# Loading the stacked Q/K operands in two half-quad pieces, starting the score-maximum pass earlier, and re-timing the interleaved jobs

A Trainium2 kernel in raw Bass, reviewed for correctness before it was run.

## The reference

~~~python
import numpy as np
import jax
import jax.numpy as jnp
def _softmax(x, axis=-1):
    return jax.nn.softmax(x, axis=axis)
def _gelu(x):
    return jax.nn.gelu(x, approximate=True)
def _silu(x):
    return jax.nn.silu(x)
def _sigmoid(x):
    return jax.nn.sigmoid(x)
def _layernorm(x, axis=-1, eps=1e-05):
    m = jnp.mean(x, axis=axis, keepdims=True)
    v = jnp.var(x, axis=axis, keepdims=True)
    return (x - m) / jnp.sqrt(v + eps)
def _scatter_add(tgt, idx, src, axis=0):
    return tgt.at[idx].add(src)
def _segment_sum(src, seg, n):
    return jax.ops.segment_sum(src, seg, n)
kernel_name = 'mk_cond_seq_d1_seqx_r2_440f1b'
def setup_inputs(seed: int=0):
    np.random.seed(seed)
    _w = jnp.asarray
    def _rec_inputs():
        import jax
        import jax.numpy as jnp
        _rk = jax.random.key(seed)
        x = 1.648e-05 + 1 * jax.random.normal(jax.random.fold_in(_rk, 1), (8, 512, 576), jnp.float32)
        _lenS = 512 - jax.random.randint(jax.random.fold_in(_rk, 7), (8,), 0, max(1, 512 // 4) + 1, jnp.int32)
        _lenS2 = 512 - jax.random.randint(jax.random.fold_in(_rk, 8), (8,), 0, max(1, 512 // 4) + 1, jnp.int32)
        cond_1152 = 0.00914911 + 1.00357 * jax.random.normal(jax.random.fold_in(_rk, 11), (8, 576), jnp.float32)
        return (x, cond_1152)
    x, cond_1152 = _rec_inputs()
    def _L0_cond_setup():
        import math
        import jax, jax.numpy as jnp
        import numpy as np
        B, T, D = (8, 512, 576)
        H = 16
        E = 4
        EPS = 1e-06
        def _layer_norm(x):
            mu = jnp.mean(x, axis=-1, keepdims=True)
            var = jnp.mean(jnp.square(x - mu), axis=-1, keepdims=True)
            return (x - mu) * jax.lax.rsqrt(var + EPS)
        def _modulate(x, shift, scale):
            return x * (1.0 + scale) + shift
        def _attention(y, qkv_w, qkv_b, out_w, out_b):
            b, t, d = y.shape
            hd = d // H
            qkv = y @ qkv_w + qkv_b
            q, k, v = jnp.split(qkv, 3, axis=-1)
            q = q.reshape(b, t, H, hd).transpose(0, 2, 1, 3)
            k = k.reshape(b, t, H, hd).transpose(0, 2, 1, 3)
            v = v.reshape(b, t, H, hd).transpose(0, 2, 1, 3)
            scores = jnp.einsum('bhqd,bhkd->bhqk', q, k) / math.sqrt(hd)
            attn = jax.nn.softmax(scores, axis=-1)
            out = jnp.einsum('bhqk,bhkd->bhqd', attn, v)
            out = out.transpose(0, 2, 1, 3).reshape(b, t, d)
            return out @ out_w + out_b
        key = jax.random.key(seed)
        ks = jax.random.split(key, 12)
        std = 0.02
        return {'x': jax.random.normal(ks[0], (B, T, D), dtype=jnp.float32), 'c': jax.random.normal(ks[1], (B, D), dtype=jnp.float32), 'qkv_w': jax.random.normal(ks[2], (D, 3 * D), dtype=jnp.float32) * std, 'qkv_b': jnp.zeros((3 * D,), dtype=jnp.float32), 'out_w': jax.random.normal(ks[3], (D, D), dtype=jnp.float32) * std, 'out_b': jnp.zeros((D,), dtype=jnp.float32), 'w1': jax.random.normal(ks[4], (D, E * D), dtype=jnp.float32) * std, 'b1': jnp.zeros((E * D,), dtype=jnp.float32), 'w2': jax.random.normal(ks[5], (E * D, D), dtype=jnp.float32) * std, 'b2': jnp.zeros((D,), dtype=jnp.float32), 'ada_w': jax.random.normal(ks[6], (D, 6 * D), dtype=jnp.float32) * std, 'ada_b': jnp.zeros((6 * D,), dtype=jnp.float32)}
    _L0_cond_all = _L0_cond_setup()
    _L0_cond_in = {k: v for k, v in _L0_cond_all.items() if k in ('qkv_w', 'qkv_b', 'out_w', 'out_b', 'w1', 'b1', 'w2', 'b2', 'ada_w', 'ada_b')}
    del _L0_cond_all
    return {'x': x, 'cond_1152': cond_1152, 'L0_cond_qkv_w': _L0_cond_in['qkv_w'], 'L0_cond_qkv_b': _L0_cond_in['qkv_b'], 'L0_cond_out_w': _L0_cond_in['out_w'], 'L0_cond_out_b': _L0_cond_in['out_b'], 'L0_cond_w1': _L0_cond_in['w1'], 'L0_cond_b1': _L0_cond_in['b1'], 'L0_cond_w2': _L0_cond_in['w2'], 'L0_cond_b2': _L0_cond_in['b2'], 'L0_cond_ada_w': _L0_cond_in['ada_w'], 'L0_cond_ada_b': _L0_cond_in['ada_b']}
def reference(x, cond_1152, L0_cond_qkv_w, L0_cond_qkv_b, L0_cond_out_w, L0_cond_out_b, L0_cond_w1, L0_cond_b1, L0_cond_w2, L0_cond_b2, L0_cond_ada_w, L0_cond_ada_b):
    import jax
    import jax.numpy as jnp
    def _L0_cond_ref(x, c, qkv_w, qkv_b, out_w, out_b, w1, b1, w2, b2, ada_w, ada_b):
        import math
        import jax, jax.numpy as jnp
        import numpy as np
        B, T, D = (8, 512, 576)
        H = 16
        E = 4
        EPS = 1e-06
        def _layer_norm(x):
            mu = jnp.mean(x, axis=-1, keepdims=True)
            var = jnp.mean(jnp.square(x - mu), axis=-1, keepdims=True)
            return (x - mu) * jax.lax.rsqrt(var + EPS)
        def _modulate(x, shift, scale):
            return x * (1.0 + scale) + shift
        def _attention(y, qkv_w, qkv_b, out_w, out_b):
            b, t, d = y.shape
            hd = d // H
            qkv = y @ qkv_w + qkv_b
            q, k, v = jnp.split(qkv, 3, axis=-1)
            q = q.reshape(b, t, H, hd).transpose(0, 2, 1, 3)
            k = k.reshape(b, t, H, hd).transpose(0, 2, 1, 3)
            v = v.reshape(b, t, H, hd).transpose(0, 2, 1, 3)
            scores = jnp.einsum('bhqd,bhkd->bhqk', q, k) / math.sqrt(hd)
            attn = jax.nn.softmax(scores, axis=-1)
            out = jnp.einsum('bhqk,bhkd->bhqd', attn, v)
            out = out.transpose(0, 2, 1, 3).reshape(b, t, d)
            return out @ out_w + out_b
        mods = (jax.nn.silu(c) @ ada_w + ada_b)[:, None, :]
        m0, m1, m2, m3, m4, m5 = jnp.split(mods, 6, axis=-1)
        y = _modulate(_layer_norm(x), m0, m1)
        x = x + m2 * _attention(y, qkv_w, qkv_b, out_w, out_b)
        y = _modulate(_layer_norm(x), m3, m4)
        y = jax.nn.gelu(y @ w1 + b1, approximate=True)
        x = x + m5 * (y @ w2 + b2)
        return x
    x = _L0_cond_ref(x, cond_1152, L0_cond_qkv_w, L0_cond_qkv_b, L0_cond_out_w, L0_cond_out_b, L0_cond_w1, L0_cond_b1, L0_cond_w2, L0_cond_b2, L0_cond_ada_w, L0_cond_ada_b)
    return x
_drawn_inputs = setup_inputs
def setup_inputs(seed=0):
    import zlib
    import numpy as np
    out = dict(_drawn_inputs(seed))
    spreads = {'L0_cond_qkv_b': (0.0, 0.574),
     'L0_cond_out_b': (0.0, 0.1),
     'L0_cond_b1': (0.0, 0.452),
     'L0_cond_b2': (0.0, 0.286),
     'L0_cond_ada_b': (0.0, 0.1)}
    factors = {}
    for name, (base, spread) in spreads.items():
        noise = np.random.default_rng([zlib.crc32(name.encode()), seed]).standard_normal(out[name].shape)
        drawn = base * np.exp(spread * noise) if base else spread * noise
        out[name] = jnp.asarray(drawn.astype(out[name].dtype))
    for name, factor in factors.items():
        out[name] = (out[name] * factor).astype(out[name].dtype)
    return out
~~~

## The kernel before

This version passed the check below.

Parts that the change does not touch are left out, as marked.

~~~python
import concourse.bass as bass
from concourse import mybir
F32 = mybir.dt.float32
F32R = mybir.dt.float32r
ACT = mybir.ActivationFunctionType
ALU = mybir.AluOpType
AX_X = mybir.AxisListType.X
B, T, D = 8, 512, 576
H, HD = 16, 36
E = 4 * D
P = 128
EPS = 1e-6
NT = T // P
NK = 5
TAIL = D - 4 * P
DP = NK * P
NQ = 4
HQ = H // NQ
NC = 2 * D // P
QW = HQ * HD
UN = 2 * H
VW = 2 * HD + 1
MW = HD + 2
HALF = D // 2
NJ = E // P
YA = 256
YB = D - YA
T_BANK = (1, 0, 1, 0, 0)
SCALE = float(HD) ** -0.5
RAW = E
CHUNKS = {0: (0, 1, 2), 1: (3, 4), 2: (5, 6), 3: (7, 8)}
def v_count(uses, half, t):
    place = half * NT + t
    if uses.jobs is PROLOGUE:
        return place
    return uses.b * 2 * NT + place + (0 if place >= NT + 2 else 2 * NT)
def p_batch(uses, c):
    if uses.jobs is PROLOGUE:
        return 0
    return uses.b if c == NC - 1 else uses.b + 1
def slot_writes(b, c):
    return b * 16 * (5 - c % 2) + 16 * (c // 2) + 16
class Layout:
    def __init__(self, nc, base):
        self.nc, self.at = nc, base
    def tile(self, name, shape, dtype=F32):
        n = 4
        for s in shape[1:]:
            n *= s
        t = self.nc.alloc_sbuf_tensor_at(name, shape, dtype, offset=self.at)
        self.at += (n + 31) // 32 * 32
        return t
def f32(ap):
    return ap.bitcast(F32)
def unit_jobs(has_next):
    jobs = {unit: [] for unit in range(UN)}
    jobs[1], jobs[3], jobs[5] = [("P", NC - 1)], [("V", 1, 2)], [("V", 1, 3)]
    if has_next:
        jobs[10], jobs[11], jobs[12] = [("T", 0), ("T", 1)], [("T", 2), ("T", 3)], [("T", 4)]
        for c, unit in enumerate((14, 16, 19, 22, 25, 28, 30)):
            jobs[unit] = [("P", c)]
        for t, unit in enumerate((17, 20, 23, 26)):
            jobs[unit] = [("V", 0, t)]
    for q in range(NQ if has_next else NQ - 1):
        jobs[8 * q + 6].append(("M", (q + 1) % NQ))
    jobs["flush"] = [("P", 7), ("V", 1, 0), ("V", 1, 1)] if has_next else []
    for t in range(NT):
        jobs["flush"] += [("Y", t, 0), ("Y", t, 1)]
    return jobs
def in_order(jobs):
    return [j for k in list(range(UN)) + ["flush"] for j in jobs[k]]
PROLOGUE = ([("T", k) for k in range(NK)] + [("P", c) for c in range(NC - 1)]
            + [("V", 0, t) for t in range(NT)] + [("V", 1, 0), ("V", 1, 1), ("M", 0)])
JOBS = {True: unit_jobs(True), False: unit_jobs(False)}
N_BODY = len(in_order(JOBS[True]))
assert N_BODY % 2 == 0
SCORE_TILES = {2: (0, 1, 2), 3: (3, 4, 5), 4: (6, 7, 8), 5: (9, 10, 11, 12), 6: (13, 14, 15)}
N_SCORE = HQ * NT
class Uses:
    def __init__(self, first, jobs, b=0):
        self.first, self.jobs, self.b = first, jobs, b
    def full(self, job):
        return self.first + self.jobs.index(job) + 1
    def before(self, job):
        earlier = [j for j in self.jobs[:self.jobs.index(job)] if self.bank(j) == self.bank(job)]
        return earlier[-1] if earlier else None
    def bank(self, job):
        return (self.first + self.jobs.index(job)) % 2
def body_uses(b, has_next):
    return Uses(b * N_BODY + len(PROLOGUE), in_order(JOBS[has_next]), b)
def conditioned_block(nc, x, cond_t, wqk, bqk, wv, bv, wo, bo, w1, b1, w2, b2, ada_w, ada_b, out):
    base = (nc.sbuf_base + 63) // 64 * 64
    lay = Layout(nc, base)
    sem = nc.alloc_semaphore
    mods = nc.dram_tensor("mods", [6, B, D], F32, kind="Internal").ap()
    qk_scr = nc.dram_tensor("qk_scr", [B, 2, 2 * D, T], F32, kind="Internal").ap()
    x1 = nc.dram_tensor("x1", [B, T, D], F32, kind="Internal").ap()
    bias_o = nc.dram_tensor("bias_o", [D], F32, kind="Internal").ap()
    ident = lay.tile("ident", [P, P])
    stats = lay.tile("stats", [P, NT, 2, 6])
    moments = lay.tile("moments", [P, NT, 2])
    rstd = lay.tile("rstd", [P, NT])
    eps_half = lay.tile("eps_half", [P, 2, NT])
    modt = lay.tile("modt", [P, 2, NK])
    phase_base = lay.at
    nident = lay.tile("nident", [P, P])
    merge_f = lay.tile("merge_f", [VW, MW])
    merge = lay.tile("merge", [VW, MW], F32R)
    bqk_sb = lay.tile("bqk_sb", [P, NC])
    rowmax = lay.tile("rowmax", [P, NT, H])
    rden = lay.tile("rden", [P, 4, NT, 1])
    negmax = lay.tile("negmax", [HQ, 2, T], F32R)
    wqk_hi = lay.tile("wqk_hi", [P, NK, 2 * D], F32R)
    wqk_lo = lay.tile("wqk_lo", [P, NK - 1, 2 * D], F32R)
    wv_hi = lay.tile("wv_hi", [P, NK, D], F32R)
    wv_lo = lay.tile("wv_lo", [P, NK - 1, D], F32R)
    wo_hi = lay.tile("wo_hi", [P, NK, D], F32R)
    wo_lo = lay.tile("wo_lo", [P, NK - 1, D], F32R)
    y_hi = lay.tile("y_hi", [P, NK, T], F32R)
    y_lo = lay.tile("y_lo", [P, NK, T], F32R)
    y_tmp = lay.tile("y_tmp", [P, 2, T])
    dense = lay.tile("dense", [P, 2, 2, T], F32R)
    xt = lay.tile("xt", [P, NT, DP])
    attn = lay.tile("attn", [P, NT, DP])
    resid_tmp = lay.tile("resid_tmp", [P, D])
    c2_sb = lay.tile("c2_sb", [P, D])
    m2_sb = lay.tile("m2_sb", [P, D])
    pv_hi = lay.tile("pv_hi", [VW, 2, T], F32R)
    pv_at = lay.at
    pv_lo = lay.tile("pv_lo", [VW, 2, T], F32R)
    pv_end = lay.at
    lay.at = pv_at
    pv_f = lay.tile("pv_f", [VW, 2, T])
    assert lay.at == pv_end
    shared = lay.at
    qs = [lay.tile(f"qs{i}", [3 * HD + 2, HQ, T], F32R) for i in range(2)]
    ks = [lay.tile(f"ks{i}", [3 * HD + 2, HQ, T], F32R) for i in range(2)]
    v_sb = lay.tile("v_sb", [P, NT, H, VW], F32R)
    e_at = lay.at
    e_lo = lay.tile("e_lo", [P, 2, 2 * T], F32R)
    e_hi = lay.tile("e_hi", [P, 2, 2 * T], F32R)
    a_end = lay.at
    lay.at = e_at
    e_f = lay.tile("e_f", [P, 2, 2 * T])
    lay.at = e_at
    at_hi = lay.tile("at_hi", [P, 2, NK, P], F32R)
    at_lo = lay.tile("at_lo", [P, 2, NK, P], F32R)
    lay.at = shared
    raw = [lay.tile(f"raw{i}", [P, NK, D]) for i in range(4)]
    cond_sb = lay.tile("cond_sb", [P, NK, B])
    cond_e = lay.tile("cond_e", [P, NK, B])
    cond_s = lay.tile("cond_s", [P, NK, B])
    mod_row = lay.tile("mod_row", [B, 2, D])
    adab_sb = lay.tile("adab_sb", [B, 6, D])
    bv_sb = lay.tile("bv_sb", [P, NK])
    bo_row = lay.tile("bo_row", [1, D])
    assert lay.at <= a_end <= nc.sbuf_usable_end, (lay.at, a_end)
    lay.at = phase_base
    w1_hi = lay.tile("w1_hi", [P, NK, E], F32R)
    w1_lo = lay.tile("w1_lo", [P, NK - 1, E], F32R)
    w2_hi = lay.tile("w2_hi", [P, NJ, D], F32R)
    w2_lo = lay.tile("w2_lo", [P, NJ, D], F32R)
    b1_sb = lay.tile("b1_sb", [P, NJ])
    m5_sb = lay.tile("m5_sb", [P, D])
    c5_sb = lay.tile("c5_sb", [P, D])
    raw_at = lay.at
    z_hi = lay.tile("z_hi", [P, NK, T], F32R)
    z_lo = lay.tile("z_lo", [P, NK, T], F32R)
    g_f = lay.tile("g_f", [P, 2, T])
    h_hi = lay.tile("h_hi", [P, 2, T], F32R)
    h_lo = lay.tile("h_lo", [P, 2, T], F32R)
    xn = lay.tile("xn", [P, NT, DP])
    xr = lay.tile("xr", [P, NT, D])
    y_out = lay.tile("y_out", [P, D])
    b_end = lay.at
    lay.at = raw_at
    raw2 = [lay.tile(f"raw2_{i}", [P, RAW]) for i in range(3)]
    assert lay.at <= b_end <= nc.sbuf_usable_end, b_end
    mm = [nc.alloc_psum_tensor(f"mm{i}", [P, 512], F32) for i in range(2)]
    pv = [nc.alloc_psum_tensor(f"pv{i}", [P, 512], F32) for i in range(2)]
    sct = nc.alloc_psum_tensor("sct", [P, 2, 512], F32)
    scs = nc.alloc_psum_tensor("scs", [P, 2, 512], F32)
    y_pair = pv
    y_own = [sct[:, 0, :], sct[:, 1, :], scs[:, 0, :], scs[:, 1, :]]
    def at_psum(t, part):
        return scs[:, t % 2, :] if part == 0 else pv[t % 2][:, 0:P]
    s_const = sem("s_const")
# ... lines 188 to 215 left out
    p_done = sem("p_done")
    dense_out = [sem(f"dense_out{i}") for i in range(2)]
    vhi_done = sem("vhi_done")
    v_done = sem("v_done")
    stack_in = [sem(f"stack_in{i}") for i in range(2)]
    scs_full = sem("scs_full")
    scs_free = sem("scs_free")
    neg_hi = sem("neg_hi")
    neg_done = sem("neg_done")
    rows_in = [sem(f"rows_in{i}") for i in range(2)]
    sct_full = sem("sct_full")
    sct_free = sem("sct_free")
    ehi_done = sem("ehi_done")
# ... lines 229 to 240 left out
    x1_out = sem("x1_out")
    sp_steps = sem("sp_steps")
    a_over = sem("a_over")
    sems_b = {n: sem("b_" + n) for n in (
# ... lines 245 to 247 left out
    def gather_mod(eng, section, b, done):
# ... lines 249 to 253 left out
        eng.dma_start(modt[TAIL:P, :, 4:5], tail).then_inc(done, 16)
    def load_rows(eng, dst, src, done):
        eng.dma_start(dst[:, 0:4, :], src[0:4 * P, :].rearrange("(k p) n -> p k n", p=P)).then_inc(done, 16)
        eng.dma_start(dst[0:TAIL, 4, :], src[4 * P:D, :]).then_inc(done, 16)
        eng.dma_start(dst[TAIL:P, 4, :], src[4 * P:D, :]).then_inc(done, 16)
    slow = nc.allow_non_contiguous_dma(reason="a feature to a partition, 5 KB a batch")
    slow.__enter__()
    block = nc.Block()
    block.__enter__()
    @block.sync
    def _(sp):
        def write_chunk(b, c):
            sp.wait_ge(p_done, b * NC + c + 1)
            sp.dma_start(qk_scr[b, :, c * P:(c + 1) * P, :].rearrange("h p t -> p h t"),
                         f32(dense[:, c % 2, :, :])).then_inc(dense_out[c % 2], 16)
        def load_stack(b, q, units=None):
            for c in CHUNKS[q] if q == 0 else (CHUNKS[q][0] - 1,) + CHUNKS[q]:
                sp.wait_ge(dense_out[c % 2], slot_writes(b, c) + 16)
                sp.sem_inc(sp_steps, 1)
            if units is not None:
                sp.wait_ge(sct_full, units)
            par = q % 2
            for dst, first, parts in ((qs[par], 0, (0, 1, 0)), (ks[par], QW, (0, 0, 1))):
                at = 2 * QW * q + first
                for n, part in enumerate(parts):
                    sp.dma_start(f32(dst[n * HD:(n + 1) * HD, :, :]),
                                 qk_scr[b, part, at:at + QW, :].rearrange("(i r) t -> r i t", r=HD)
                                 ).then_inc(stack_in[par], 16)
        def load_neg(count, q):
            sp.wait_ge(neg_done, count)
            for n in range(2):
                sp.dma_start(f32(qs[q % 2][3 * HD + n:3 * HD + n + 1, :, :]), f32(negmax[:, n, :])
                             ).then_inc(rows_in[q % 2], 16)
        def load_x(b, done):
            for t in range(NT):
                sp.dma_start(xt[:, t, 0:D], x[b, t * P:(t + 1) * P, :]).then_inc(done, 16)
        for s in dense_out:
            sp.sem_inc(s, 16)
        sp.sem_inc(x1_out, 16)
        load_rows(sp, cond_sb, cond_t, s_small)
        for s in range(6):
# ... lines 295 to 304 left out
        for s in range(6):
# ... lines 306 to 309 left out
            if s == 1:
                for i in range(2):
                    sp.wait_ge(s_mod_out[i], 16)
                gather_mod(sp, 0, 0, modt_in)
        for i, w in enumerate((wv, wo)):
            sp.wait_ge(s_w_hi, i + 1)
            sp.wait_ge(s_w_lo, 2 * i + 2)
            load_rows(sp, raw[2 + i], w, s_rawk[2 + i])
        for i in range(2):
            sp.wait_ge(s_mod_out[i], 48)
        for c in range(3):
            write_chunk(0, c)
        sp.wait_ge(s_w_hi, 4)
        sp.wait_ge(s_w_lo, 8)
        sp.wait_ge(s_bo_done, 2)
        sp.dma_start(bias_o.rearrange("(o n) -> o n", o=1), bo_row[:, :]).then_inc(s_bo_out, 16)
        sp.wait_ge(s_bo_out, 16)
        sp.wait_ge(s_const, 12)
        load_stack(0, 0)
        for c in range(3, 5):
            write_chunk(0, c)
        load_stack(0, 1)
        for c in range(5, NC - 1):
            write_chunk(0, c)
        load_neg(1, 0)
        def body(b, has_next):
            if has_next:
                sp.wait_ge(x1_out, b * 64 + 16)
                load_x(b + 1, xn_in)
                sp.wait_ge(y_done, b * NK + NK)
                gather_mod(sp, 0, b + 1, modt_in)
            write_chunk(b, NC - 1)
            load_neg(b * NQ + 2, 1)
            load_stack(b, 2, b * UN + 8 + 1)
            if has_next:
                sp.wait_ge(mm_full, body_uses(b, has_next).full(("T", NK - 1)))
            sp.wait_ge(x1_out, b * 64 + 16)
            load_x(b, xr_in)
            sp.dma_start(m2_sb[:, :], mods[2, b].partition_broadcast(P)).then_inc(m2_in, 16)
            sp.dma_start(c2_sb[:, :], bias_o.partition_broadcast(P)).then_inc(m2_in, 16)
            if has_next:
                write_chunk(b + 1, 0)
            load_neg(b * NQ + 3, 2)
            load_stack(b, 3, b * UN + 16 + 1)
            if has_next:
                for c in (1, 2, 3):
                    write_chunk(b + 1, c)
            load_neg(b * NQ + 4, 3)
            if has_next:
                load_stack(b + 1, 0, b * UN + 24 + 1)
                for c in (4, 5, 6):
                    write_chunk(b + 1, c)
                load_neg(b * NQ + 5, 0)
                load_stack(b + 1, 1, b * UN + UN + 1)
                write_chunk(b + 1, 7)
            for t in range(NT):
                sp.wait_ge(r_add, b * NT + t + 2)
                sp.dma_start(x1[b, t * P:(t + 1) * P, :], xt[:, t, 0:D]).then_inc(x1_out, 16)
        with sp.Fori(0, B - 1) as b:
            body(b, True)
        body(B - 1, False)
        sp.wait_ge(x1_out, 64 * B + 16)
        s = sems_b
        sp.wait_ge(a_over, 4)
        sp.dma_start(b1_sb[:, :], b1).then_inc(s["small"], 16)
        for n in range(10):
# ... lines 376 to 379 left out
            if n < 4:
                sp.dma_start(slot[:, :], w1[n * P:(n + 1) * P, :]).then_inc(done, 16)
            elif n == 4:
                sp.dma_start(slot[0:TAIL, :], w1[4 * P:D, :]).then_inc(done, 16)
                sp.dma_start(slot[TAIL:P, :], w1[4 * P:D, :]).then_inc(done, 16)
            else:
                j = 4 * (n - 5)
                m = min(4, NJ - j)
# ... lines 388 to 396 left out
        def body_b(b, has_next):
# ... lines 398 to 405 left out
            for t in range(NT):
                sp.wait_ge(s["o_add"], b * NT + t + 2)
                sp.dma_start(out[b, t * P:(t + 1) * P, :], xr[:, t, :]).then_inc(s["out"], 16)
        sp.sem_inc(s["out"], 16)
        with sp.Fori(0, B - 1) as b:
            body_b(b, True)
# ... lines 412 to 414 left out
    def _(pool):
        def inverse_deviation(count, var_sem, done):
# ... lines 417 to 419 left out
            pool.tensor_tensor(rstd[:, :], rstd[:, :], eps_half[:, 1, :], ALU.pow).then_inc(done, 1)
        for n, (m, v) in enumerate(((ident[:, :], 0.0), (nident[:, :], 0.0), (merge_f[:, :], 0.0),
                                    (eps_half[:, 0, :], EPS), (eps_half[:, 1, :], -0.5))):
            if n:
                pool.wait_ge(s_const, n)
            pool.memset(m, v).then_inc(s_const, 1)
        for n, (m, fill) in enumerate(((ident, 1.0), (nident, -1.0))):
            pool.wait_ge(s_const, 5 + n)
            pool.affine_select(out=m[:, :], in_=m[:, :], compare_op=ALU.not_equal, fill=fill,
                               base=0, pattern=[[-1, P]], channel_multiplier=1).then_inc(s_const, 1)
        pool.wait_ge(s_const, 7)
        pool.affine_select(out=merge_f[:, 0:HD], in_=merge_f[:, 0:HD], compare_op=ALU.not_equal, fill=1.0,
                           base=0, pattern=[[-1, HD]], channel_multiplier=1).then_inc(s_const, 1)
        pool.wait_ge(s_const, 8)
        pool.affine_select(out=merge_f[:, :], in_=merge_f[:, :], compare_op=ALU.not_equal, fill=1.0,
                           base=-HD, pattern=[[-1, MW]], channel_multiplier=1).then_inc(s_const, 1)
        inverse_deviation(1, var_done, rstd_done)
        pool.wait_ge(s_w_hi, 4)
# ... lines 438 to 442 left out
        for i in range(2):
            pool.wait_ge(s_const, 10 + i)
            pool.memset(f32(ks[i][96:3 * HD + 2, :, :]), 1.0).then_inc(s_const, 1)
        pool.wait_ge(s_const, 12)
        pool.memset(f32(v_sb[:, :, :, VW - 1:VW]), 1.0).then_inc(s_const, 1)
# ... lines 448 to 488 left out
    def _(act):
        def chunk_hi(b, c, uses):
            act.wait_ge(mm_full, uses.full(("P", c)))
            act.wait_ge(dense_out[c % 2], slot_writes(b, c))
            act.activation(dense[:, c % 2, 0, :], mm[uses.bank(("P", c))][:, :], ACT.Identity,
                           bias=bqk_sb[:, c:c + 1]).then_inc(p_hi, 1)
        def v_high(half, t, uses):
            act.wait_ge(mm_full, uses.full(("V", half, t)))
            hd = H // 2
            act.activation(v_sb[:, t, half * hd:(half + 1) * hd, 0:HD],
                           mm[uses.bank(("V", half, t))][:, 0:HALF].rearrange("p (h d) -> p h d", d=HD),
                           ACT.Copy).then_inc(vhi_done, 1)
        def modulate(b, k, uses):
# ... lines 502 to 511 left out
        act.activation(cond_e[:, :, :], cond_sb[:, :, :], ACT.Exp, scale=-1.0).then_inc(s_cond, 1)
        for n, (dst, col) in enumerate(((wqk_hi, 0), (wqk_hi, D), (wv_hi, 0), (wo_hi, 0))):
            act.wait_ge(s_rawk[n], 48)
            act.activation(dst[:, :, col:col + D], raw[2 + n % 2][:, :, :], ACT.Copy).then_inc(s_w_hi, 1)
        act.wait_ge(s_const, 9)
        act.activation(merge[:, :], merge_f[:, :], ACT.Copy).then_inc(s_const, 1)
# ... lines 518 to 525 left out
        act.activation(negmax[:, 0, :], mm[pro.bank(("M", 0))][0:HQ, :], ACT.Copy).then_inc(neg_hi, 1)
        act.sem_inc(sct_free, 1)
        def head_out(b, h):
            act.wait_ge(pv_done, b * UN + 2 * h + 4)
            if h >= 2:
                act.wait_ge(o_full, b * H + h - 1)
            act.activation(pv_f[:, h % 2, :], pv[h % 2][0:VW, :], ACT.Copy)
            act.activation(pv_hi[:, h % 2, :], pv[h % 2][0:VW, :], ACT.Copy).then_inc(pvhi_done, 1)
        def body(b, has_next):
            uses = body_uses(b, has_next)
            for unit in range(UN):
                n = b * UN + unit
                act.wait_ge(sct_full, n + 2)
                act.wait_ge(pv_done, n + 1)
                act.activation(e_f[:, unit % 2, :].rearrange("p (k t) -> p k t", k=2), sct[:, :, :],
                               ACT.Exp, scale=SCALE).then_inc(sct_free, 1)
                act.wait_ge(sct_free, n + 2)
                act.activation(e_hi[:, unit % 2, :], e_f[:, unit % 2, :], ACT.Copy).then_inc(ehi_done, 1)
                for job in JOBS[has_next][unit]:
                    if job[0] == "P":
                        chunk_hi(p_batch(uses, job[1]), job[1], uses)
                    elif job[0] == "V":
                        v_high(job[1], job[2], uses)
                    elif job[0] == "T":
                        modulate(b + 1, job[1], uses)
                if unit % 2 == 0 and unit >= 2:
                    head_out(b, unit // 2 - 1)
                for job in JOBS[has_next][unit]:
                    if job[0] == "M":
                        q = job[1]
                        act.wait_ge(mm_full, uses.full(job))
                        before = (q - 1) % NQ
                        act.wait_ge(rows_in[before % 2], b * 64 + 32 * (before // 2) + 32)
                        act.activation(negmax[:, 0, :], mm[uses.bank(job)][0:HQ, :], ACT.Copy).then_inc(neg_hi, 1)
            head_out(b, H - 1)
            if has_next:
                chunk_hi(b + 1, 7, uses)
                v_high(1, 0, uses)
            for t in range(NT):
                if t == 2 and has_next:
                    v_high(1, 1, uses)
                for n, (lo, hi) in enumerate(((0, 4), (4, 5))):
                    act.wait_ge(x_full, b * 2 * NT + 2 * t + n + 1)
                    if t >= 2 and n == 0:
                        act.wait_ge(mm_full, uses.full(("Y", t - 2, 1)))
                    act.activation(at_hi[:, t % 2, lo:hi, :], at_psum(t, n).rearrange("p (k t) -> p k t", t=P),
                                   ACT.Copy).then_inc(at_hi_done, 1)
# ... lines 573 to 575 left out
        act.wait_ge(at_hi_done, 2 * NT * B)
        act.sem_inc(a_over, 1)
        s = sems_b
        for n in range(10):
            act.wait_ge(s_rawk[n % 3], 48 + 16 * (n // 3 + 1) + (16 if n % 3 == 1 and n >= 4 else 0))
            if n < 5:
                dst, src = w1_hi[:, n, :], raw2[n % 3][:, :]
            else:
                j = 4 * (n - 5)
                m = min(4, NJ - j)
                dst, src = w2_hi[:, j:j + m, :], raw2[n % 3][:, 0:m * D].rearrange("p (j n) -> p j n", n=D)
            act.activation(dst, src, ACT.Copy).then_inc(s["w_hi"], 1)
        def modulate_b(b, k, full):
            act.wait_ge(s["mm_full"], full)
            if k == 0:
                act.wait_ge(s["modt_in"], b * 64 + 64)
            if k >= 2:
                act.wait_ge(s["z_done"], b * NK + k - 1)
            elif not (isinstance(b, int) and b == 0):
                act.wait_ge(s["h_done"], b * NJ + k - 1)
            act.activation(g_f[:, k % 2, :], mm[T_BANK[k]][:, :], ACT.Identity, bias=modt[:, 0, k:k + 1],
# ... lines 597 to 599 left out
        def body_b(b, has_next):
# ... lines 601 to 608 left out
            if has_next:
                for k in range(NK):
                    modulate_b(b + 1, k, (b + 1) * (NK + NJ) + k + 1)
        act.sem_inc(s["g_done"], 1)
        act.wait_ge(s["small"], 16)
        for k in range(NK):
# ... lines 615 to 619 left out
    def _(dve):
# ... lines 621 to 644 left out
        def v_low(half, t, uses):
            dve.wait_ge(vhi_done, v_count(uses, half, t) + 1)
            heads = slice(half * H // 2, (half + 1) * H // 2)
            dve.tensor_tensor(v_sb[:, t, heads, HD:2 * HD],
                              mm[uses.bank(("V", half, t))][:, 0:HALF].rearrange("p (h d) -> p h d", d=HD),
                              f32(v_sb[:, t, heads, 0:HD]), ALU.subtract).then_inc(v_done, 1)
        def max_of(n, q, tile):
            dve.wait_ge(scs_full, n + 1)
            i, t = divmod(tile, NT)
            dve.tensor_reduce(rowmax[:, t, q * HQ + i:q * HQ + i + 1], scs[:, tile % 2, :], AX_X, ALU.max
                              ).then_inc(scs_free, 1)
        def neg_low(count, q, uses):
            bank = uses.bank(("M", q))
# ... lines 658 to 663 left out
        dve.wait_ge(s_cond, 1)
        dve.tensor_scalar(cond_e[:, :, :], cond_e[:, :, :], 1.0, None, ALU.add).then_inc(s_cond, 1)
        dve.wait_ge(s_cond, 2)
        dve.reciprocal(cond_e[:, :, :], cond_e[:, :, :]).then_inc(s_cond, 1)
# ... lines 668 to 716 left out
        def norm(b, h):
            dve.wait_ge(o_full, b * H + h + 1)
            src = pv[h % 2][:, 0:NT * 64].rearrange("p (t c) -> p t c", c=64)
            dve.reciprocal(rden[:, h % 4, :, :], src[:, :, HD:HD + 1]).then_inc(rden_done, 1)
            dve.wait_ge(rden_done, b * H + h + 1)
            dve.tensor_tensor(attn[:, :, h * HD:(h + 1) * HD], src[:, :, 0:HD],
                              rden[:, h % 4, :, :].to_broadcast([P, NT, HD]), ALU.mult).then_inc(o_done, 1)
        def body(b, has_next):
            uses = body_uses(b, has_next)
# ... lines 726 to 796 left out
        for n in range(10):
# ... lines 798 to 804 left out
            else:
                j = 4 * (n - 5)
                m = min(4, NJ - j)
                dve.tensor_tensor(w2_lo[:, j:j + m, :], r[:, 0:m * D].rearrange("p (j n) -> p j n", n=D),
                                  f32(w2_hi[:, j:j + m, :]), ALU.subtract).then_inc(s["w_lo"], 1)
        def norm_b(b, first):
            if first:
                for t in range(NT):
# ... lines 813 to 859 left out
    def _(pe):
        def bank_free(uses, job):
# ... lines 862 to 868 left out
            if kind == "T":
                pe.wait_ge(ytmp_done, (0 if prologue else b + 1) * NK + n + 1)
            elif kind == "P":
                pe.wait_ge(p_done, p_batch(uses, n) * NC + n + 1)
            elif kind == "V":
                pe.wait_ge(v_done, v_count(uses, n, last[2]) + 1)
            elif kind == "M":
                pe.wait_ge(neg_done, 1 if prologue else b * NQ + (n - 1) % NQ + 2)
            else:
                pe.wait_ge(yb_done, b * 2 * NT + 2 * n + last[2] + 2)
        def split_product(acc, w_hi, w_lo, y_h, y_l, chunks=range(NK), before=None):
            for k in chunks:
                if before is not None:
# ... lines 882 to 885 left out
            return last
        def project(b, c, uses, part=None):
            job = ("P", c)
            if part != 1:
# ... lines 890 to 899 left out
        def project_v(half, t, uses):
# ... lines 901 to 903 left out
            cols = slice(half * HALF, (half + 1) * HALF)
            toks = slice(t * P, (t + 1) * P)
            acc = mm[bank][:, 0:HALF]
            n = 0
# ... lines 908 to 920 left out
        def scores(n, q, tile):
            if not (isinstance(n, int) and n < 2):
                pe.wait_ge(scs_free, n - 1)
            i, t = divmod(tile, NT)
            pe.matmul(scs[:, tile % 2, :], qs[q % 2][0:3 * HD, i, t * P:(t + 1) * P],
                      ks[q % 2][0:3 * HD, i, :], start=True, stop=True).then_inc(scs_full, 1)
        def maxima(q, uses):
            job = ("M", q)
            bank = uses.bank(job)
# ... lines 930 to 935 left out
        for s in range(6):
            pe.wait_ge(s_ada[s % 2], 48 * (s // 2 + 1))
            for half in range(2):
                if s >= 1:
                    pe.wait_ge(s_mod_row, 2 * s - 1 + half)
                for k in range(NK):
                    rows = P if k < NK - 1 else TAIL
                    last = pe.matmul(scs[0:B, half, 0:HALF], cond_s[0:rows, k, :],
                                     raw[s % 2][0:rows, k, half * HALF:(half + 1) * HALF],
# ... lines 945 to 955 left out
        for half in range(2):
            for k in range(NK):
                rows = P if k < NK - 1 else TAIL
                last = pe.matmul(pv[half][0:1, 0:HALF], bv_sb[0:rows, k:k + 1],
                                 raw[3][0:rows, k, half * HALF:(half + 1) * HALF],
                                 start=(k == 0), stop=(k == NK - 1))
            last.then_inc(s_bo_full, 1)
        for c in range(3, NC - 1):
            project(0, c, pro)
        pe.wait_ge(s_w_lo, 6)
        for half, t in [(0, t) for t in range(NT)] + [(1, 0), (1, 1)]:
            project_v(half, t, pro)
        pe.wait_ge(stack_in[0], 96)
        pe.wait_ge(s_mod_row, 12)
        for n in range(N_SCORE):
            scores(n, 0, n)
        pe.wait_ge(scs_free, N_SCORE)
        maxima(0, pro)
        pe.sem_inc(sct_full, 1)
        pe.sem_inc(pv_done, 2)
        pe.wait_ge(s_w_lo, 8)
        pe.wait_ge(s_const, 13)
        pe.wait_ge(v_done, NT + 2)
        pe.wait_ge(s_bo_done, 2)
        pe.wait_ge(neg_done, 1)
        def product(b, unit):
            h, pair = divmod(unit, 2)
            pe.wait_ge(elo_done, b * UN + unit + 1)
            if pair == 0 and h >= 2:
                pe.wait_ge(o_done, b * (H + 1) + h - 1)
            for kk in range(2):
                for part, e in enumerate((e_hi, e_lo)):
                    last = pe.matmul(pv[h % 2][0:VW, :], v_sb[:, 2 * pair + kk, h, :],
                                     e[:, unit % 2, kk * T:(kk + 1) * T],
                                     start=(pair == 0 and kk == 0 and part == 0),
                                     stop=(pair == 1 and kk == 1 and part == 1))
            last.then_inc(pv_done, 1)
        def merge_head(b, h):
            pe.wait_ge(pvlo_done, b * H + h + 1)
            for t in range(NT):
                for n, part in enumerate((pv_hi, pv_lo)):
                    last = pe.matmul(pv[h % 2][:, 64 * t:64 * t + MW], part[:, h % 2, t * P:(t + 1) * P],
                                     merge[:, :], start=(n == 0), stop=(n == 1))
            last.then_inc(o_full, 1)
        def body(b, has_next):
            uses = body_uses(b, has_next)
            for unit in range(UN):
                q, u = divmod(unit, 8)
                h = unit // 2
                par = q % 2
                if u == 0:
                    pe.wait_ge(stack_in[par], b * 192 + 96 * (q // 2) + 96)
                    pe.wait_ge(rows_in[par], b * 64 + 32 * (q // 2) + 32)
                if unit == 0:
                    pe.wait_ge(v_done, b * 2 * NT + NT)
                if unit == UN // 2:
                    pe.wait_ge(v_done, b * 2 * NT + 2 * NT)
                pe.wait_ge(sct_free, b * UN + unit + 1)
                for kk in range(2):
                    kt = 2 * (unit % 2) + kk
                    last = pe.matmul(sct[:, kk, :], ks[par][:, h % HQ, kt * P:(kt + 1) * P],
                                     qs[par][:, h % HQ, :], start=True, stop=True)
                last.then_inc(sct_full, 1)
                if unit % 2 == 0 and unit >= 4:
                    merge_head(b, unit // 2 - 2)
                nq = (q + 1) % NQ
                tiles = SCORE_TILES.get(u, ()) if q < 3 or has_next else ()
                sn = (b * NQ + q + 1) * N_SCORE
                if tiles and tiles[0] == 0:
                    nb = b if q < 3 else b + 1
                    pe.wait_ge(stack_in[nq % 2], nb * 192 + 96 * (nq // 2) + 96)
                for tile in tiles[:1]:
                    scores(sn + tile, nq, tile)
                for job in JOBS[has_next][unit]:
                    if job[0] == "P":
                        project(p_batch(uses, job[1]), job[1], uses, 1)
                    elif job[0] == "V":
                        project_v(job[1], job[2], uses)
                    elif job[0] == "T":
                        if job[1] == 0:
                            pe.wait_ge(xhat_done, b * NT + 2 * NT)
                        transpose_y(job[1], uses)
                for job in JOBS[has_next].get(unit + 1, ()):
                    if job[0] == "P":
                        project(p_batch(uses, job[1]), job[1], uses, 0)
                for tile in tiles[1:2]:
                    scores(sn + tile, nq, tile)
                if unit >= 1:
                    product(b, unit - 1)
                for tile in tiles[2:]:
                    scores(sn + tile, nq, tile)
                for job in JOBS[has_next][unit]:
                    if job[0] == "M":
                        pe.wait_ge(scs_free, sn + N_SCORE)
                        maxima(job[1], uses)
            product(b, UN - 1)
            merge_head(b, H - 2)
            if has_next:
                project(b + 1, 7, uses)
            merge_head(b, H - 1)
            if has_next:
                project_v(1, 0, uses)
            def transpose_attn(t):
                for n, chunks in enumerate((range(4), (4,))):
                    if t >= 2:
                        pe.wait_ge(at_done, b * 2 * NT + 2 * (t - 2) + n + 1)
                    for m, k in enumerate(chunks):
                        last = pe.transpose(at_psum(t, n)[:, m * P:(m + 1) * P], attn[:, t, k * P:(k + 1) * P],
                                            ident[:, :])
                    last.then_inc(x_full, 1)
            def output(t):
                pe.wait_ge(at_done, b * 2 * NT + 2 * t + 2)
                for half in range(2):
                    job = ("Y", t, half)
                    bank = uses.bank(job)
                    bank_free(uses, job)
                    cols = slice(half * HALF, (half + 1) * HALF)
                    acc = mm[bank][:, 0:HALF]
                    n = 0
# ... lines 1075 to 1092 left out
        body(B - 1, False)
        pe.wait_ge(mm_full, len(PROLOGUE) + N_BODY * (B - 1) + len(in_order(JOBS[False])))
        pe.sem_inc(a_over, 1)
        s = sems_b
        pe.wait_ge(s["w_lo"], 10)
        def transpose_b(b, k):
# ... lines 1099 to 1101 left out
            if k >= 2:
                pe.wait_ge(s["ztmp_done"], b * NK + (1, 2, 4)[k - 2])
            elif not (isinstance(b, int) and b == 0):
                pe.wait_ge(s["g_done"], b * NJ + k)
            for t in range(NT):
                last = pe.transpose(mm[bank][:, t * P:(t + 1) * P], xn[:, t, k * P:(k + 1) * P], ident[:, :])
            last.then_inc(s["mm_full"], 1)
        def up(b, j):
            bank = (j + 1) % 2
            if j < 2:
                pe.wait_ge(s["ztmp_done"], b * NK + (3, 5)[j])
            else:
                pe.wait_ge(s["g_done"], b * NJ + j)
            cols = slice(j * P, (j + 1) * P)
            split_product(mm[bank][:, :], lambda k: w1_hi[:, k, cols], lambda k: w1_lo[:, k, cols],
                          lambda k: z_hi[:, k, :], lambda k: z_lo[:, k, :],
                          before=(lambda k: pe.wait_ge(s["z_done"], b * NK + k + 1)) if j == 0 else None
                          ).then_inc(s["mm_full"], 1)
        def down(b, j):
# ... lines 1121 to 1156 left out
def kernel(**inputs):
# ... lines 1158 to 1173 left out
    for name, v in laid.items():
        v = _np.ascontiguousarray(v)
        arrays[f"in_{name}"] = v
        args.append(nc.dram_tensor(f"in_{name}", v.shape, _mybir.dt.from_np(v.dtype), kind="ExternalInput").ap())
    args.append(nc.dram_tensor("out_x", (B, T, D), F32, kind="ExternalOutput").ap())
# ... lines 1179 to 1182 left out
~~~

## The change

The change spreads the row-maximum score tiles of the next head quad over units 0 to 5 of the current quad instead of 2 to 6. To allow this, each stack load is split into two halves of two heads, and a half is reloaded as soon as the four units that read its heads are over. The maxima job moves to the front of its unit on the tensor and scalar engines, and the transposes, projections and V jobs are shifted to suit. The sync queue's sequence of chunk writes, stack loads and negative-maximum loads is reordered to match.

~~~diff
--- before.py
+++ after.py
@@ -55,15 +55,17 @@
 def unit_jobs(has_next):
     jobs = {unit: [] for unit in range(UN)}
     jobs[1], jobs[3], jobs[5] = [("P", NC - 1)], [("V", 1, 2)], [("V", 1, 3)]
     if has_next:
-        jobs[10], jobs[11], jobs[12] = [("T", 0), ("T", 1)], [("T", 2), ("T", 3)], [("T", 4)]
-        for c, unit in enumerate((14, 16, 19, 22, 25, 28, 30)):
-            jobs[unit] = [("P", c)]
-        for t, unit in enumerate((17, 20, 23, 26)):
-            jobs[unit] = [("V", 0, t)]
+        for k, unit in enumerate((10, 11, 11, 12, 13)):
+            jobs[unit].append(("T", k))
     for q in range(NQ if has_next else NQ - 1):
         jobs[8 * q + 6].append(("M", (q + 1) % NQ))
+    if has_next:
+        for c, unit in enumerate((15, 17, 19, 22, 25, 28, 31)):
+            jobs[unit].append(("P", c))
+        for t, unit in enumerate((20, 23, 26, 29)):
+            jobs[unit].append(("V", 0, t))
     jobs["flush"] = [("P", 7), ("V", 1, 0), ("V", 1, 1)] if has_next else []
     for t in range(NT):
         jobs["flush"] += [("Y", t, 0), ("Y", t, 1)]
     return jobs
@@ -73,9 +75,9 @@
             + [("V", 0, t) for t in range(NT)] + [("V", 1, 0), ("V", 1, 1), ("M", 0)])
 JOBS = {True: unit_jobs(True), False: unit_jobs(False)}
 N_BODY = len(in_order(JOBS[True]))
 assert N_BODY % 2 == 0
-SCORE_TILES = {2: (0, 1, 2), 3: (3, 4, 5), 4: (6, 7, 8), 5: (9, 10, 11, 12), 6: (13, 14, 15)}
+SCORE_TILES = {0: (0, 1), 1: (2, 3, 4), 2: (5, 6, 7), 3: (8, 9, 10), 4: (11, 12, 13), 5: (14, 15)}
 N_SCORE = HQ * NT
 class Uses:
     def __init__(self, first, jobs, b=0):
         self.first, self.jobs, self.b = first, jobs, b
@@ -265,20 +267,22 @@
         def write_chunk(b, c):
             sp.wait_ge(p_done, b * NC + c + 1)
             sp.dma_start(qk_scr[b, :, c * P:(c + 1) * P, :].rearrange("h p t -> p h t"),
                          f32(dense[:, c % 2, :, :])).then_inc(dense_out[c % 2], 16)
-        def load_stack(b, q, units=None):
-            for c in CHUNKS[q] if q == 0 else (CHUNKS[q][0] - 1,) + CHUNKS[q]:
-                sp.wait_ge(dense_out[c % 2], slot_writes(b, c) + 16)
-                sp.sem_inc(sp_steps, 1)
+        def load_stack(b, q, half, units=None):
+            if half == 0:
+                for c in CHUNKS[q] if q == 0 else (CHUNKS[q][0] - 1,) + CHUNKS[q]:
+                    sp.wait_ge(dense_out[c % 2], slot_writes(b, c) + 16)
+                    sp.sem_inc(sp_steps, 1)
             if units is not None:
-                sp.wait_ge(sct_full, units)
+                sp.wait_ge(sct_full, units + 4 * half + 4 + 1)
             par = q % 2
+            heads = slice(2 * half, 2 * half + 2)
             for dst, first, parts in ((qs[par], 0, (0, 1, 0)), (ks[par], QW, (0, 0, 1))):
-                at = 2 * QW * q + first
+                at = 2 * QW * q + first + 2 * half * HD
                 for n, part in enumerate(parts):
-                    sp.dma_start(f32(dst[n * HD:(n + 1) * HD, :, :]),
-                                 qk_scr[b, part, at:at + QW, :].rearrange("(i r) t -> r i t", r=HD)
+                    sp.dma_start(f32(dst[n * HD:(n + 1) * HD, heads, :]),
+                                 qk_scr[b, part, at:at + 2 * HD, :].rearrange("(i r) t -> r i t", r=HD)
                                  ).then_inc(stack_in[par], 16)
         def load_neg(count, q):
             sp.wait_ge(neg_done, count)
             for n in range(2):
@@ -324,12 +328,14 @@
         sp.wait_ge(s_bo_done, 2)
         sp.dma_start(bias_o.rearrange("(o n) -> o n", o=1), bo_row[:, :]).then_inc(s_bo_out, 16)
         sp.wait_ge(s_bo_out, 16)
         sp.wait_ge(s_const, 12)
-        load_stack(0, 0)
+        load_stack(0, 0, 0)
+        load_stack(0, 0, 1)
         for c in range(3, 5):
             write_chunk(0, c)
-        load_stack(0, 1)
+        load_stack(0, 1, 0)
+        load_stack(0, 1, 1)
         for c in range(5, NC - 1):
             write_chunk(0, c)
         load_neg(1, 0)
         def body(b, has_next):
@@ -338,30 +344,36 @@
                 load_x(b + 1, xn_in)
                 sp.wait_ge(y_done, b * NK + NK)
                 gather_mod(sp, 0, b + 1, modt_in)
             write_chunk(b, NC - 1)
+            load_stack(b, 2, 0, b * UN)
             load_neg(b * NQ + 2, 1)
-            load_stack(b, 2, b * UN + 8 + 1)
+            load_stack(b, 2, 1, b * UN)
+            load_stack(b, 3, 0, b * UN + 8)
             if has_next:
                 sp.wait_ge(mm_full, body_uses(b, has_next).full(("T", NK - 1)))
             sp.wait_ge(x1_out, b * 64 + 16)
             load_x(b, xr_in)
             sp.dma_start(m2_sb[:, :], mods[2, b].partition_broadcast(P)).then_inc(m2_in, 16)
             sp.dma_start(c2_sb[:, :], bias_o.partition_broadcast(P)).then_inc(m2_in, 16)
+            load_neg(b * NQ + 3, 2)
             if has_next:
                 write_chunk(b + 1, 0)
-            load_neg(b * NQ + 3, 2)
-            load_stack(b, 3, b * UN + 16 + 1)
-            if has_next:
-                for c in (1, 2, 3):
-                    write_chunk(b + 1, c)
+            load_stack(b, 3, 1, b * UN + 8)
+            if has_next:
+                write_chunk(b + 1, 1)
+                write_chunk(b + 1, 2)
+                load_stack(b + 1, 0, 0, b * UN + 16)
             load_neg(b * NQ + 4, 3)
             if has_next:
-                load_stack(b + 1, 0, b * UN + 24 + 1)
-                for c in (4, 5, 6):
-                    write_chunk(b + 1, c)
+                write_chunk(b + 1, 3)
+                load_stack(b + 1, 0, 1, b * UN + 16)
+                write_chunk(b + 1, 4)
+                load_stack(b + 1, 1, 0, b * UN + 24)
+                write_chunk(b + 1, 5)
                 load_neg(b * NQ + 5, 0)
-                load_stack(b + 1, 1, b * UN + UN + 1)
+                load_stack(b + 1, 1, 1, b * UN + 24)
+                write_chunk(b + 1, 6)
                 write_chunk(b + 1, 7)
             for t in range(NT):
                 sp.wait_ge(r_add, b * NT + t + 2)
                 sp.dma_start(x1[b, t * P:(t + 1) * P, :], xt[:, t, 0:D]).then_inc(x1_out, 16)
@@ -547,17 +559,16 @@
                     elif job[0] == "V":
                         v_high(job[1], job[2], uses)
                     elif job[0] == "T":
                         modulate(b + 1, job[1], uses)
-                if unit % 2 == 0 and unit >= 2:
-                    head_out(b, unit // 2 - 1)
-                for job in JOBS[has_next][unit]:
-                    if job[0] == "M":
+                    elif job[0] == "M":
                         q = job[1]
                         act.wait_ge(mm_full, uses.full(job))
                         before = (q - 1) % NQ
                         act.wait_ge(rows_in[before % 2], b * 64 + 32 * (before // 2) + 32)
                         act.activation(negmax[:, 0, :], mm[uses.bank(job)][0:HQ, :], ACT.Copy).then_inc(neg_hi, 1)
+                if unit % 2 == 0 and unit >= 2:
+                    head_out(b, unit // 2 - 1)
             head_out(b, H - 1)
             if has_next:
                 chunk_hi(b + 1, 7, uses)
                 v_high(1, 0, uses)
@@ -964,9 +975,9 @@
             project(0, c, pro)
         pe.wait_ge(s_w_lo, 6)
         for half, t in [(0, t) for t in range(NT)] + [(1, 0), (1, 1)]:
             project_v(half, t, pro)
-        pe.wait_ge(stack_in[0], 96)
+        pe.wait_ge(stack_in[0], 192)
         pe.wait_ge(s_mod_row, 12)
         for n in range(N_SCORE):
             scores(n, 0, n)
         pe.wait_ge(scs_free, N_SCORE)
@@ -1003,9 +1014,9 @@
                 q, u = divmod(unit, 8)
                 h = unit // 2
                 par = q % 2
                 if u == 0:
-                    pe.wait_ge(stack_in[par], b * 192 + 96 * (q // 2) + 96)
+                    pe.wait_ge(stack_in[par], b * 384 + 192 * (q // 2) + 192)
                     pe.wait_ge(rows_in[par], b * 64 + 32 * (q // 2) + 32)
                 if unit == 0:
                     pe.wait_ge(v_done, b * 2 * NT + NT)
                 if unit == UN // 2:
@@ -1020,15 +1031,18 @@
                     merge_head(b, unit // 2 - 2)
                 nq = (q + 1) % NQ
                 tiles = SCORE_TILES.get(u, ()) if q < 3 or has_next else ()
                 sn = (b * NQ + q + 1) * N_SCORE
-                if tiles and tiles[0] == 0:
-                    nb = b if q < 3 else b + 1
-                    pe.wait_ge(stack_in[nq % 2], nb * 192 + 96 * (nq // 2) + 96)
+                nb = b if q < 3 else b + 1
+                if u in (0, 3) and tiles:
+                    pe.wait_ge(stack_in[nq % 2], nb * 384 + 192 * (nq // 2) + (96 if u == 0 else 192))
                 for tile in tiles[:1]:
                     scores(sn + tile, nq, tile)
                 for job in JOBS[has_next][unit]:
-                    if job[0] == "P":
+                    if job[0] == "M":
+                        pe.wait_ge(scs_free, sn + N_SCORE)
+                        maxima(job[1], uses)
+                    elif job[0] == "P":
                         project(p_batch(uses, job[1]), job[1], uses, 1)
                     elif job[0] == "V":
                         project_v(job[1], job[2], uses)
                     elif job[0] == "T":
@@ -1043,12 +1057,8 @@
                 if unit >= 1:
                     product(b, unit - 1)
                 for tile in tiles[2:]:
                     scores(sn + tile, nq, tile)
-                for job in JOBS[has_next][unit]:
-                    if job[0] == "M":
-                        pe.wait_ge(scs_free, sn + N_SCORE)
-                        maxima(job[1], uses)
             product(b, UN - 1)
             merge_head(b, H - 2)
             if has_next:
                 project(b + 1, 7, uses)
~~~

## The check

The check is the build for the chip, then a run in the instruction-level simulator with its race detector on. The run must end, and the outputs must be finite and agree with the reference within bounds. The ways it can end:

A. it passes
B. a data race: two accesses to the same memory (SBUF, PSUM or DRAM) that nothing orders, a PSUM bank conflict among them
C. a semaphore race: a wait that different increments can meet, or an increment or clear that is not ordered with a wait and can change what the wait sees
D. deadlock or hang: instructions wait on each other for ever, whether the build finds the cycle, the simulator stops, or the run times out
E. NaN or inf turns up in an output or on the way
F. wrong values: finite, but they differ from the reference by more than the check allows
G. a read of memory that was never written or still holds another tile's data, or an access out of bounds
H. the build refuses the kernel: no space, an operand or instruction that the hardware rules do not allow, or a check of the builder such as low-precision accumulation
I. the chip stops the program with an error

## The review, before the run

**Slices and chunks: safe.** `at = 2 * QW * q + first + 2 * half * HD` is 288q + {0, 144} + 72·half. With r=36 this yields `[36, 2, 512]`, which fits `dst[..., heads, :]`. Quads 0 to 3 need chunks 0–2, 2–4, 4–6 and 6–8. Each is written and waited on before its half 0, and half 1 follows in SP order.

**Overwriting qs/ks: safe.** `sct_full` starts at 1, so `units + 4 * half + 4 + 1` means that the four units reading those heads are done. Scores for that quad ran one quad earlier on the in-order PE. `load_neg` rewrites rows 108–109 for all four heads, and it always follows the half-1 wait of its quad.

**Tiles against halves: safe.** Units 0–2 cover tiles 0–7, which are heads 0 and 1. Tile 8, the first of head 2, comes at u=3 behind the larger wait.

**mm banks: safe.** There are still 34 jobs, which is even. The only new inversion is unit 22, `[M3, P3]`, where P3's part 0 is issued in unit 21. P3 and M3 use opposite banks. Assuming part 0 does not increment `mm_full`, M3 and P3 still count in list order.

**scs at unit 0: safe.** The flush's attention transposes use scs, but `output(3)` waits for all eight `at_done` of the batch before the next body's first score.

**Deadlock: none found.**
- Chunk 0 (unit 15) precedes half 1 of quad 3, which unit 19 needs.
- Chunks 1 and 2 (units 17, 19) precede half 0 of the next quad 0, needed at unit 24.
- `load_neg` for quads 1, 2, 3 and 0 follows M at units 6, 14, 22 and 30, before units 8, 16, 24 and the next 0.
- ACT now handles M before `head_out`, which matches PE, where maxima precede `product`.
- The DVE body is not shown. It must take its tiles from `SCORE_TILES`.

**stack_in totals: right.** One half is 6 DMAs × 16 = 96, one quad is 192, and one parity per batch is 384. The full waits (`+ 192`) agree.

**stack_in partial wait: not closed.** The new wait is `(96 if u == 0 else 192)`. At u=0, PE wants half 0's six DMAs, but half 1's six DMAs increment the same `stack_in[par]`.

The prologue issues `load_stack(0, 1, 0)` and `load_stack(0, 1, 1)` back to back. Twelve DMAs are then outstanding on `stack_in[1]`, and nothing waits on that semaphore until unit 0 of batch 0 asks for 96. Five DMAs of half 0 plus one of half 1 reach 96 just as well.

The body has the same gap. Half 0 of quad 2 is issued after unit 3, and half 1 after `sct_full >= b*UN + 9`, which is unit 7. PE first waits for half 0 in unit 8, after half 1 may have been issued. SP never waits for half 0 to land. Quads 3, 0 and 1 follow the same pattern.

Issue from a single queue does not help. The Trainium skill's "DMA: Bandwidth & Descriptors" page says that completion is not FIFO per issuing engine, and it asks for one semaphore per in-flight slot.

The old code had only whole-quad waits, with the next load on that semaphore issued after PE had passed the wait. `dense_out` and `rows_in` are likewise split by slot. In simulated time half 0 probably lands first, so values would come out right. The ordering is still unproven, and a semaphore check should object before any wrong number appears. The cure is a separate semaphore for each half.

**Least trust:** the `+ 96` wait on `stack_in[nq % 2]` at u=0. Numerics are unchanged.

Chances: A 19, B 7, C 66, D 4, E 1, F 1, G 1, H 1, I 0.
Forecast: C.

## The result

The version failed with a semaphore race.

~~~text
SemaphoreRace: PE (I-8238) waits for semaphore $140 stack_in1 >= 96, which can be met by SP (I-236) (incremented it to 16), SP (I-237) (incremented it to 32), SP (I-238) (incremented it to 48), SP (I-239) (incremented it to 64), SP (I-240) (incremented it to 80), SP (I-241) (incremented it to 96) and also by SP (I-242) (incremented it to 112), SP (I-243) (incremented it to 128), SP (I-244) (incremented it to 144), SP (I-245) (incremented it to 160), SP (I-246) (incremented it to 176), SP (I-247) (incremented it to 192): on hardware the wait may pass after either.
~~~

## The repair

A later version passed the same check. Against the failing version:

~~~diff
--- before.py
+++ after.py
@@ -213,19 +213,19 @@
     xhat_done = sem("xhat_done")
     ytmp_done = sem("ytmp_done")
     yhi_done = sem("yhi_done")
     y_done = sem("y_done")
     p_hi = sem("p_hi")
     p_done = sem("p_done")
     dense_out = [sem(f"dense_out{i}") for i in range(2)]
     vhi_done = sem("vhi_done")
     v_done = sem("v_done")
-    stack_in = [sem(f"stack_in{i}") for i in range(2)]
+    stack_in = [[sem(f"stack{i}_half{j}_in") for j in range(2)] for i in range(2)]
     scs_full = sem("scs_full")
     scs_free = sem("scs_free")
     neg_hi = sem("neg_hi")
     neg_done = sem("neg_done")
     rows_in = [sem(f"rows_in{i}") for i in range(2)]
     sct_full = sem("sct_full")
     sct_free = sem("sct_free")
     ehi_done = sem("ehi_done")
     elo_done = sem("elo_done")
@@ -276,19 +276,19 @@
             if units is not None:
                 sp.wait_ge(sct_full, units + 4 * half + 4 + 1)
             par = q % 2
             heads = slice(2 * half, 2 * half + 2)
             for dst, first, parts in ((qs[par], 0, (0, 1, 0)), (ks[par], QW, (0, 0, 1))):
                 at = 2 * QW * q + first + 2 * half * HD
                 for n, part in enumerate(parts):
                     sp.dma_start(f32(dst[n * HD:(n + 1) * HD, heads, :]),
                                  qk_scr[b, part, at:at + 2 * HD, :].rearrange("(i r) t -> r i t", r=HD)
-                                 ).then_inc(stack_in[par], 16)
+                                 ).then_inc(stack_in[par][half], 16)
         def load_neg(count, q):
             sp.wait_ge(neg_done, count)
             for n in range(2):
                 sp.dma_start(f32(qs[q % 2][3 * HD + n:3 * HD + n + 1, :, :]), f32(negmax[:, n, :])
                              ).then_inc(rows_in[q % 2], 16)
         def load_x(b, done):
             for t in range(NT):
                 sp.dma_start(xt[:, t, 0:D], x[b, t * P:(t + 1) * P, :]).then_inc(done, 16)
         for s in dense_out:
@@ -970,19 +970,20 @@
                 last = pe.matmul(pv[half][0:1, 0:HALF], bv_sb[0:rows, k:k + 1],
                                  raw[3][0:rows, k, half * HALF:(half + 1) * HALF],
                                  start=(k == 0), stop=(k == NK - 1))
             last.then_inc(s_bo_full, 1)
         for c in range(3, NC - 1):
             project(0, c, pro)
         pe.wait_ge(s_w_lo, 6)
         for half, t in [(0, t) for t in range(NT)] + [(1, 0), (1, 1)]:
             project_v(half, t, pro)
-        pe.wait_ge(stack_in[0], 192)
+        pe.wait_ge(stack_in[0][0], 96)
+        pe.wait_ge(stack_in[0][1], 96)
         pe.wait_ge(s_mod_row, 12)
         for n in range(N_SCORE):
             scores(n, 0, n)
         pe.wait_ge(scs_free, N_SCORE)
         maxima(0, pro)
         pe.sem_inc(sct_full, 1)
         pe.sem_inc(pv_done, 2)
         pe.wait_ge(s_w_lo, 8)
         pe.wait_ge(s_const, 13)
@@ -1009,38 +1010,39 @@
                                      merge[:, :], start=(n == 0), stop=(n == 1))
             last.then_inc(o_full, 1)
         def body(b, has_next):
             uses = body_uses(b, has_next)
             for unit in range(UN):
                 q, u = divmod(unit, 8)
                 h = unit // 2
                 par = q % 2
                 if u == 0:
-                    pe.wait_ge(stack_in[par], b * 384 + 192 * (q // 2) + 192)
+                    for half in range(2):
+                        pe.wait_ge(stack_in[par][half], b * 192 + 96 * (q // 2) + 96)
                     pe.wait_ge(rows_in[par], b * 64 + 32 * (q // 2) + 32)
                 if unit == 0:
                     pe.wait_ge(v_done, b * 2 * NT + NT)
                 if unit == UN // 2:
                     pe.wait_ge(v_done, b * 2 * NT + 2 * NT)
                 pe.wait_ge(sct_free, b * UN + unit + 1)
                 for kk in range(2):
                     kt = 2 * (unit % 2) + kk
                     last = pe.matmul(sct[:, kk, :], ks[par][:, h % HQ, kt * P:(kt + 1) * P],
                                      qs[par][:, h % HQ, :], start=True, stop=True)
                 last.then_inc(sct_full, 1)
                 if unit % 2 == 0 and unit >= 4:
                     merge_head(b, unit // 2 - 2)
                 nq = (q + 1) % NQ
                 tiles = SCORE_TILES.get(u, ()) if q < 3 or has_next else ()
                 sn = (b * NQ + q + 1) * N_SCORE
                 nb = b if q < 3 else b + 1
                 if u in (0, 3) and tiles:
-                    pe.wait_ge(stack_in[nq % 2], nb * 384 + 192 * (nq // 2) + (96 if u == 0 else 192))
+                    pe.wait_ge(stack_in[nq % 2][u // 3], nb * 192 + 96 * (nq // 2) + 96)
                 for tile in tiles[:1]:
                     scores(sn + tile, nq, tile)
                 for job in JOBS[has_next][unit]:
                     if job[0] == "M":
                         pe.wait_ge(scs_free, sn + N_SCORE)
                         maxima(job[1], uses)
                     elif job[0] == "P":
                         project(p_batch(uses, job[1]), job[1], uses, 1)
                     elif job[0] == "V":
~~~

## Why

**The fault.** Each half of a stack load issues six DMAs, three into `qs[par]` and three into `ks[par]`. All of them end in `).then_inc(stack_in[par], 16)`, so both halves count on one semaphore. The tensor engine then asks for half of that total:

`pe.wait_ge(stack_in[nq % 2], nb * 384 + 192 * (nq // 2) + (96 if u == 0 else 192))`

**How the message arises.** On the first trip, `b` is 0. In unit 0, `q` is 0, so `nq` is 1 and `nb` is 0. The wait is therefore for `stack_in[1]` to reach 0 + 0 + 96.

Before the body, the sync queue runs `load_stack(0, 1, 0)` and `load_stack(0, 1, 1)` one after the other with no `units` argument. These are the first twelve DMAs on that semaphore. In issue order they raise it from 16 to 96 for half 0 and from 112 to 192 for half 1, which are the values printed for I-236 to I-247.

Nothing makes half 1 wait until half 0 has landed, or until PE has passed its wait. Any six completions among the twelve make 96. The wait is meant to prove that half 0 is in place, and it does not. PE then runs tiles 0 to 7 in units 0 to 2, reading heads 0 and 1 of `qs[1]` and `ks[1]`.

The body repeats the pattern. Half 0 of quad 2 is issued after unit 3, and half 1 after unit 7. PE's `+ 96` wait comes in unit 8, after that unit's own `sct` matmuls, so half 1 may already be in flight. Quad 3 and the next batch's quads 0 and 1 are alike. The printed message names only the first case; the others follow from the code.

**The repair.** The curing lines are three:
- `stack_in` becomes a pair of semaphores per parity, one for each half.
- The DMA increments `stack_in[par][half]`.
- The early wait becomes `stack_in[nq % 2][u // 3]` with `nb * 192 + 96 * (nq // 2) + 96`. At u=0 it looks at half 0, at u=3 at half 1.

Now 96 counts on one semaphore are exactly the six DMAs of one half. The next six on that semaphore are issued only behind a `sct_full` wait that PE reaches after passing its own wait. Half 0 of quad 2, for instance, needs `sct_full >= b*UN + 5`, reached in unit 3, and PE waited for half 0 of quad 0 before that. This is a real ordering and not a silenced check.

The prologue's pair of `96` waits and the loop over `half` at `u == 0` only carry the whole-quad waits to the new semaphores. Those waits, `192` and `+ 192`, already needed all twelve DMAs and were not ambiguous.

The repair leaves alone the moved jobs, `SCORE_TILES`, the order of `write_chunk` and `load_neg`, the earlier maxima, and the head slices. The repaired version passes with all of them, so none of them by itself fails this check.

**Not settled.** The failing run was stopped by the check, so it does not show whether any score tile read stale data in simulated time. Making SP wait for half 0 before issuing half 1 should also order the wait, at the cost of overlap (not run).

## On a chip

It could do harm on a chip: the Trainium skill's "DMA: Bandwidth & Descriptors" page says completion is not FIFO per issuing engine and reports stale reads on trn2 when two DMAs in flight shared a semaphore, so PE could read rows of heads 0 and 1 that have not landed. In the code shown these early tiles feed only the row maxima; the scores behind the exponentials come after the whole-quad wait, so a wrong maximum would largely cancel between numerator and denominator unless it made the exponentials overflow or vanish. No chip run is shown.

## The review in hindsight

The review named the right letter and the right wait. The step that decided it was to ask which DMAs can make up the 96, instead of stopping at the totals, which were correct: "Five DMAs of half 0 plus one of half 1 reach 96 just as well." It placed this at unit 0 of batch 0, with the prologue's two back-to-back loads on `stack_in[1]`, and the tool reported exactly that pair.

It also saw why the old version passed: whole-quad waits, with the next load on the same semaphore issued only after PE had passed. Its proposed cure, "a separate semaphore for each half", is what the repair does. The repair leaves unchanged the head slices, the overwrite waits, the tile order and the bank order that it marked safe.

It did not say what an early pass would spoil. The early tiles feed only the row maxima in the code shown, which bears on the harm but not on the letter.

## What to carry to other kernels

When a load is split into pieces so that a consumer can start on the first, a wait for part of the count on the old shared semaphore does not say which piece landed while more than one piece can be in flight. For each wait on DMA completions, list every increment that can be in flight when it is evaluated; if more are outstanding than the wait demands, and nothing makes the later ones wait until the earlier ones have landed or the wait has passed, it proves nothing about any one of them. Issue order on one queue does not repair this. Give each piece its own semaphore, and check that something makes the next load on it wait until the earlier one has landed or the consumer has passed its wait.
